# A change to a kernel

A Trainium2 kernel in raw Bass. Each change is traced through the code before it is run; then its result is given, and at the end why.

## The inputs

From the reference program:

~~~python
kernel_name = 'mk_gnn_resnorm_d4_gnn_r32_8bfa0f'
~~~

The reference program's inputs, by name, type and shape:

~~~text
x: float32 [3125, 64]
src: int32 [103125]
dst: int32 [103125]
edge_attr_32: float32 [103125, 32]
edge_weight: float32 [103125]
edge_weight1: float32 [103125, 1]
L0_gnn_W1: float32 [129, 64]
L0_gnn_b1: float32 [64]
L0_gnn_W2: float32 [64, 64]
L0_gnn_b2: float32 [64]
L1_gnn_We: float32 [32, 64]
L1_gnn_be: float32 [64]
L1_gnn_W1: float32 [64, 64]
L1_gnn_b1: float32 [64]
L1_gnn_W2: float32 [64, 64]
L1_gnn_b2: float32 [64]
L1_gnn_eps_gin: float32 []
L1_gnn_gamma: float32 [64]
L1_gnn_beta: float32 [64]
L2_gnn_layer_weights: float32 [4]
~~~

## The kernel

This version passes the check below. Parts that the changes do not touch are left out, as marked.

~~~python
from contextlib import ExitStack
import numpy as np
import concourse.bass as bass
from concourse import mybir
N, F, E, ED = 3125, 64, 103125, 32
P = 128
NB = -(-N // P)
NP = NB * P
SBE = 8 * P
NSB = -(-E // SBE)
EP = NSB * SBE
NT = EP // P
NCODE = NSB + 1
NROW = 16 * -(-NSB // 16)
EPL = NROW * SBE
WIN = 6
STEP = 5
PW = 3
PAIR = 16
LEAD = 4
CH = 512
NCH = N // CH
LASTW = 64
NCOL = NCH * CH + LASTW
NPAIR = NCOL // PAIR
NWIN = PW * NPAIR
TPW = 2
PT = PW * TPW
WE = TPW * P
WQ = NWIN // 6
RES = 9
# ... lines 32 to 38 stand in the diff
TURN_AT = 5
WTS, WTS1, WTSQ = 16 * 3, 16 * 3, 16 * 4
HALF = 96
EPS = 1e-5
ALPHA = 0.1
K2, K3 = 3, 10
KTOT = K2 + K3
CORDER = [0, NCH] + list(range(1, NCH))
NPOS = NCH + 1
NPIECE = NCH * NPC
TINY = float(np.finfo(np.float32).tiny)
C_ALL = 6
C_ACC = 7
V_DST, V_MIN, V_OVER, V_BASE, V_REL, V_CODE, V_WORST = 1, 2, 3, 6, 8, 14, 15
B_NEXT, B_MIN, B_DST, B_WORST, B_EW, B_HI = 1, 2, 3, 4, 5, 6
L_HOLDS, L_ROW0, L_LOW, L_ROWS = 3, 4, 19, 21
WARM = 12
PER, SLICES, PARTS = 5 * P, 5, 3
GT = 2
TILES = ((6, 7), (6, 7))
PER2 = len(TILES[0]) + len(TILES[1])
TABW = PARTS * NB * F // 2
# ... lines 61 to 71 left out
def build(nc, x, src, dst, eattr, ew, ew1, W1_0, b1_0, W2_0, b2_0, We, be, W1_1, b1_1, W2_1, b2_1,
          eps_gin, gamma, beta, lw, xt, src_cols, out):
    f32, i32, bf16 = mybir.dt.float32, mybir.dt.int32, mybir.dt.bfloat16
    ALU, ACT, AX = mybir.AluOpType, mybir.ActivationFunctionType, mybir.AxisListType.X
    ds = bass.ds
    ctx = ExitStack()
    with ctx:
        def sem(name):
            return ctx.enter_context(nc.semaphore(name))
        WORDS = 53200
        arena = ctx.enter_context(nc.sbuf_tensor("arena", [P, WORDS], f32))
        top = [0]
        def take(words):
            at = top[0]
            top[0] += words
            assert top[0] <= WORDS, (top[0], WORDS)
            return at
        def at(start, *shape, parts=P, part0=0):
            n = int(np.prod(shape))
            ap = arena[part0:part0 + parts, start:start + n]
            if len(shape) == 2:
                ap = ap.rearrange("p (a b) -> p a b", b=shape[1])
            if len(shape) == 3:
                ap = ap.rearrange("p (a b c) -> p a b c", b=shape[1], c=shape[2])
            return ap
        o_wres = take(RES * NCOL)
# ... lines 98 to 123 stand in the diff
        o_stage = take(2 * STR * QC)
# ... lines 125 to 131 stand in the diff
        o_rel = take(NSB * 8)
        o_ew = take(NSB * 8)
        o_wrec = take(2 * PT * 4)
        o_base = take(NSB)
        o_idx = take(2 * 8)
        o_lorow = take(NWIN)
        xa = at(o_xa, NB, F)
        aggT = at(o_agg, NP)
        stage = at(o_stage, 2, STR, QC)
        alo = at(o_alo, 2, PT, P)
        outer = at(o_outer, 2, PT, NB * WIN)
        X = at(o_tab, TABW).bitcast(bf16).rearrange("p (a s r f) -> p a s r f", a=SLICES, s=PARTS, f=F)
        SOH = at(o_tab + TABW, GT * SLICES * P // 2).bitcast(bf16).rearrange("p (z a e) -> p z a e", z=GT, e=P)
        codes = at(o_tab + TABW + GT * SLICES * P // 2, 2, GT, P)
# ... lines 146 to 152 stand in the diff
        EAT = at(o_oht, 2, 256)
        WEBD = at(o_qd, 256)
        rel = at(o_rel, NSB * 8)
        ewall = at(o_ew, NSB, 8)
        ewflat = at(o_ew, NSB * 8)
        wrec = at(o_wrec, 2, PT, 4)
        base_row = at(o_base, NSB, parts=1).bitcast(i32)
        idx = at(o_idx, 2, 8).bitcast(i32)
        lo_row = at(o_lorow, NWIN, parts=1).bitcast(i32)
        idxall = at(take(NCODE * 8), NCODE * 8).bitcast(i32)
        t = [o_wres]
        def tmp(words):
            a = t[0]
            t[0] += words
            assert t[0] <= o_iota
            return a
        dstN = at(tmp(SBE), SBE, parts=NROW).bitcast(i32)
        srcN = at(tmp(SBE), SBE, parts=NROW).bitcast(i32)
        ewN = at(tmp(SBE), SBE, parts=NROW)
        ew1N = at(tmp(SBE), SBE, parts=NSB)
        srcI = [at(tmp(SBE), SBE, parts=NROW).bitcast(i32) for _ in range(2)]
        rec = at(tmp(4 * SBE), SBE, 4, parts=NROW)
        dstF = at(tmp(SBE), SBE, parts=NROW)
        dstC = at(tmp(SBE), SBE, parts=NSB)
        bits = at(tmp(SBE), SBE, parts=NSB)
        over = at(tmp(6), 6, parts=NSB)
        bminD = at(tmp(NSB), NSB, parts=NSB)
        bB = at(tmp(NSB), NSB)
        starts = at(tmp(NWIN), NWIN, parts=NSB)
        above = at(tmp(NWIN), NWIN, parts=NSB)
        holds = at(tmp(NWIN), NWIN, parts=NSB)
        edges = at(tmp(2), 2, parts=NSB)
        below = at(tmp(CH), CH, parts=WQ)
        lohi = at(tmp(30), 30, parts=WQ)
# ... lines 187 to 190 left out
        srcT = at(tmp(GT * P), GT, P, parts=NCODE)
        hiT = at(tmp(GT * P), GT, P, parts=NCODE)
        codeT = at(tmp(GT * P), GT, P, parts=NCODE)
        iotaW = at(o_stage, NP)
        genB = [at(o_alo, NCOL), at(o_g, NCOL)]
        genA = [at(o_g + NCOL + P * b, P) for b in range(2)]
        genrec = at(o_tab, NT, 4)
        assert NCOL <= o_tab - o_alo and NCOL + 2 * P <= o_ew - o_g
# ... lines 199 to 212 left out
        o_l1 = o_g
        w1n = at(o_l1, F, parts=F)
        w2n = at(o_l1 + F, HALF, parts=F + 1)
        b1n = at(o_l1 + F + HALF, 1, parts=F)
# ... lines 217 to 221 left out
        x2 = at(take(NB * F), NB, F)
        assert o_lo == o_xa
        o_ring = take(RING * PIECE * CH)
        ring = at(o_ring, RING, PIECE * CH)
        xs = [at(take(NB * F), NB, F) for _ in range(2)]
        comb = at(take(NB * F), NB, F)
        gb = at(take(NB * F), NB, F)
        accS = at(take(3 * CH), 3, CH)
        accL = at(take(P), P)
        post = at(take(4 * F), 4, F)
        nsc = at(take(12 * NB), 12, NB)
        lwt = at(take(16), 16)
        deg_str = at(take((NCH + 1) * STR), NCH + 1, STR)
        banks = [ctx.enter_context(nc.psum_tensor(f"bank{i}", [P, CH], f32)) for i in range(8)]
        psW = [banks[0][:, 0:NB * PAIR], banks[1][:, 0:NB * PAIR]]
        psPre = banks[2]
        psT = banks[4]
        psSeg = banks[5]
        iotaP = banks[7][:, P:2 * P]
        wcols = banks[7][:, 0:PW * WIN]
        dsel = banks[7][:, 32:32 + PT * WIN].rearrange("p (a b) -> p a b", b=WIN)
# ... lines 243 to 255 left out
        s.consts = sem("consts")
# ... lines 257 to 316 left out
        s.flag = sem("flag")
# ... lines 318 to 325 left out
        def layer_signals(layer):
# ... lines 327 to 333 left out
            r.seg = two(f"seg{layer}")
            r.agg = two(f"agg{layer}")
# ... lines 336 to 355 left out
        R = [layer_signals(0), layer_signals(1)]
# ... lines 357 to 359 left out
        def edge_loop(eng, layer, superblock, quarter_end=None, after=None):
            r = R[layer]
            lead = 0 if layer else LEAD
            for i in range(lead):
                superblock(r, i, i // 2, i % 2, None, None, None, None, None, True)
                if after:
                    after(i)
            with eng.Fori(0, NLOOP // 16) as u:
                for q in range(2):
                    with eng.Fori(0, 4) as m:
                        for b in range(2):
                            h = 8 * u + 4 * q + m + lead // 2
                            kh = 8 * u + 4 * q + m + layer * (NLOOP // 2)
                            superblock(r, 2 * h + b, h, b, 2 * kh + b, kh, q, 2 * m + b, u + layer * (NLOOP // 16), True)
                    if quarter_end:
                        quarter_end(2 * u + q + layer * (NLOOP // 8), q, u + layer * (NLOOP // 16))
            for i in range(lead + NLOOP, NSB):
                k = i + NLOOP
                if layer == 0 or k >= NPAIR:
                    k = None
                superblock(r, i, i // 2, i % 2, k, None if k is None else k // 2, None, i - NLOOP, None, i + 1 < NSB)
            if layer == 1 and quarter_end:
                quarter_end(NQ, None, None)
        def by_order(eng, general, ordered):
            is_bad = eng.value_load(flag, min_val=0, max_val=1)
            with eng.If(is_bad > 0):
                general()
            with eng.Else():
                ordered()
# ... lines 389 to 397 left out
        def fetched(h, b):
            return PER2 * h + b * len(TILES[0])
        def following(h, b):
            return (h, 1) if b == 0 else (h + 1, 0)
        def exists(r, i):
            return not isinstance(i, int) or i < (NCODE if r is R[0] else NSB)
# ... lines 404 to 410 left out
        def _(sp):
# ... lines 412 to 421 left out
            sp.wait_ge(s.flag, 1)
# ... lines 423 to 426 left out
            def superblock(r, i, h, b, k, kh, q, mb, qh, more):
                if exists(r, i + 1):
                    load_code(r, i + 1, 1 - b)
                if r is R[0]:
# ... lines 431 to 433 left out
                    for half in range(2):
                        sp.dma_start(QD[(SPAN + 1) * half:(SPAN + 1) * half + SPAN, b, F * half:F * half + F],
                                     d_q[ds(base, SPAN), :]).then_inc(r.qd[b], 16)
# ... lines 437 to 439 left out
                if k is not None:
                    sp.wait_ge(s.low_v, L_ROWS)
                    sp.wait_ge(s.st_rec, 16)
                    for w in range(PW):
                        lo = sp.value_load(lo_row[0:1, ds(PW * k + w, 1)], min_val=0, max_val=EP - WE)
# ... lines 445 to 452 left out
            def ordered0():
                sp.dma_start(codes[:, 0, :, :].rearrange("p z e -> p (z e)"), d_code[0:1, :].to_broadcast([P, GT * P])).then_inc(R[0].code[0], 16)
                edge_loop(sp, 0, superblock)
# ... lines 456 to 458 left out
            def general(r):
                with sp.Fori(0, NSB) as i:
                    sp.wait_ge(r.m_agg, (NCH + 1) * i + 1)
                    sp.dma_start(idx[:, 0, :], rows(src, i)).then_inc(r.m_ld, 16)
                    sp.dma_start(idx[:, 1, :], rows(dst, i)).then_inc(r.m_ld, 16)
                    if r is R[1]:
                        sp.dma_start(EAT[:, 0, :], eattr[:, ds(256 * i, 256)]).then_inc(r.m_ld, 16)
                sp.wait_ge(r.m_agg, (NCH + 1) * NSB + 1)
            def general0():
# ... lines 468 to 477 left out
                general(R[0])
            by_order(sp, general0, ordered0)
# ... lines 480 to 483 left out
            def ordered1():
                sp.dma_start(codes[:, 0, :, :].rearrange("p z e -> p (z e)"), d_code[0:1, :].to_broadcast([P, GT * P])).then_inc(R[1].code[0], 16)
                edge_loop(sp, 1, superblock)
            by_order(sp, lambda: general(R[1]), ordered1)
# ... lines 488 to 526 left out
                    sp.dma_start(out[(NB - 1) * P:N, :], x2[0:N - (NB - 1) * P, NB - 1, :]).then_inc(s.st_out, 16)
            sp.wait_ge(s.st_out, 16 * NPOS)
        @block.gpsimd
        def _(pool):
            g = nc.gpsimd
            g.memset(ident, 0.0).then_inc(s.ident, 1)
            pool.wait_ge(s.ident, 1)
            g.affine_select(out=ident, in_=ident, compare_op=ALU.not_equal, fill=1.0, base=0,
                            pattern=[[-1, P]], channel_multiplier=1).then_inc(s.ident, 1)
            g.memset(ones, 1.0).then_inc(s.ident, 1)
            pool.wait_ge(s.ident, 3)
            g.memset(xT[F:F + 1, :], 1.0).then_inc(s.clear, 1)
            pool.wait_ge(s.clear, 2)
            g.iota(iota, pattern=[[1, P]], base=0, channel_multiplier=0, allow_small_or_imprecise_dtypes=True).then_inc(s.consts, 1)
            pool.wait_ge(s.ld_dst, 16)
            g.tensor_scalar(dstC, dstN[0:NSB, :], float(N - 1), None, ALU.min).then_inc(s.dst_c, 1)
            g.memset(at(o_qd, 2, P), 0.0).then_inc(s.clear, 1)
            g.iota(first, pattern=[[PAIR, 2], [STEP, PW]], base=0, channel_multiplier=2 * PAIR, allow_small_or_imprecise_dtypes=True).then_inc(s.consts, 1)
            g.iota(starts, pattern=[[PAIR, NPAIR], [STEP, PW]], base=0, channel_multiplier=0, allow_small_or_imprecise_dtypes=True).then_inc(s.consts, 1)
            g.iota(qtab0, pattern=[[P, SLICES]], base=0, channel_multiplier=1, allow_small_or_imprecise_dtypes=True).then_inc(s.consts, 1)
            g.iota(wcols0, pattern=[[STEP, PW], [1, WIN]], base=-PAIR, channel_multiplier=0, allow_small_or_imprecise_dtypes=True).then_inc(s.consts, 1)
            g.memset(aggT, 0.0).then_inc(s.consts, 1)
# ... lines 549 to 555 stand in the diff
                                         bass.IndirectOffsetOnAxis(ap=idx[:, b, j:j + 1], axis=0)).then_inc(r.g[b], 16)
            pool.wait_ge(s.flag, 1)
            def general(r):
                with pool.Fori(0, NSB) as i:
                    pool.wait_ge(r.m_ld, 16 * (2 if r is R[0] else 3) * (i + 1))
                    pool.wait_ge(r.m_dst, i + 1)
                    pool.nop(nofuse=True)
                    for j in range(8):
                        g.indirect_dma_start(G[:, 0, j, 0:F], None, d_p if r is R[0] else d_t1,
                                             bass.IndirectOffsetOnAxis(ap=idx[:, 0, j:j + 1], axis=0)).then_inc(r.m_g, 16)
                    if r is R[0]:
                        for j in range(8):
                            g.indirect_dma_start(G[:, 1, j, 0:F], None, d_q,
                                                 bass.IndirectOffsetOnAxis(ap=idx[:, 1, j:j + 1], axis=0)).then_inc(r.m_g, 16)
            def general0():
                pool.wait_ge(s.st_q, 32)
                g.iota(iotaW, pattern=[[1, NP]], base=0, channel_multiplier=0, allow_small_or_imprecise_dtypes=True).then_inc(s.gen_iota, 1)
                general(R[0])
            pool.wait_ge(s.st_p, 32)
            by_order(pool, general0, lambda: edge_loop(pool, 0, superblock))
            pool.wait_ge(s.st_t1, 16)
            by_order(pool, lambda: general(R[1]), lambda: edge_loop(pool, 1, superblock))
            g.memset(accL, 0.0).then_inc(s.consts, 1)
        @block.vector
        def _(v):
            d = nc.vector
            start_rings(v, [s.pair_v, [s.pair_step]] + [x for r in R for x in (r.agg, r.add, [r.m_agg, r.soh])])
            V_IN = [0]
            def prep(ins):
                V_IN[0] += 1
                ins.then_inc(s.prep_v, 1)
                v.wait_ge(s.prep_v, V_IN[0])
            d.memset(w1ab[F:F + 1, :], 0.0).then_inc(s.clear1, 1)
            d.memset(w2p, 0.0).then_inc(s.clear, 1)
            v.wait_ge(s.ld_dst, 16)
            prep(d.tensor_copy(dstF, dstN))
            assert V_IN[0] == V_DST
            v.wait_ge(s.ident, 3)
            line = dstF[0:NSB, :]
            prep(d.tensor_scalar(bminD, ident[0:NSB, 0:NSB], line[:, 0:1], None, ALU.mult))
            assert V_IN[0] == V_MIN
            nxt = banks[4][0:NSB, 128:128 + WE]
            last = SBE - WE
            def unsorted(to, later, shift, earlier, bits_):
                v.wait_ge(s.bad, to)
                d.scalar_tensor_tensor(bits_, later, float(-shift), earlier, ALU.add, ALU.is_lt,
# ... lines 602 to 605 left out
            unsorted(1, line[:, WE:SBE], WIN, dstC[:, 0:last], bits[:, 0:last])
            v.wait_ge(s.bc_t, B_NEXT)
            unsorted(2, nxt, WIN, dstC[:, last:SBE], bits[:, 0:WE])
            d.scalar_tensor_tensor(over[:, 3:4], nxt[:, 0:1], 0.0, dstC[:, SBE - 1:SBE], ALU.add, ALU.is_lt).then_inc(s.bad, 1)
            d.scalar_tensor_tensor(over[:, 4:5], line[:, 0:1], float(SPAN - 1), dstC[:, SBE - 1:SBE], ALU.add, ALU.is_lt).then_inc(s.bad, 1)
            v.wait_ge(s.bad, 5)
            prep(d.tensor_reduce(over[:, 5:6], over[:, 0:5], AX, ALU.max))
            assert V_IN[0] == V_OVER
            prep(d.tensor_copy(edges[:, 1:2], nxt[:, 0:1]))
            v.wait_ge(s.bc_t, B_MIN)
            prep(d.tensor_copy(base_row, banks[5][0:1, 0:NSB]))
            prep(d.tensor_copy(bB, banks[5][:, 0:NSB]))
            assert V_IN[0] == V_BASE
            v.wait_ge(s.bc_t, B_DST)
            for half in range(2):
                prep(d.tensor_tensor(rel.rearrange("p (i k) -> p k i", k=8)[:, 4 * half:4 * half + 4, :],
# ... lines 622 to 625 left out
            prep(d.tensor_copy(srcT, srcN[0:NCODE, :].rearrange("p (q k) -> p k q", k=8)[:, 8 - GT:8, :]))
            prep(d.tensor_scalar(hiT, srcT, float(PER), None, ALU.is_ge))
            for part in range(2, SLICES):
                prep(d.scalar_tensor_tensor(hiT, srcT, float(PER * part), hiT, ALU.is_ge, ALU.add))
            prep(d.scalar_tensor_tensor(codeT, hiT, float(-PER), srcT, ALU.mult, ALU.add))
            assert V_IN[0] == V_CODE
            v.wait_ge(s.bc_t, B_WORST)
            prep(d.tensor_reduce(worst, banks[7][0:1, 0:NSB], AX, ALU.max))
            assert V_IN[0] == V_WORST
            d.tensor_scalar(flag, worst, 0.0, None, ALU.is_gt).then_inc(s.flag, 1)
            v.wait_ge(s.flag, 1)
# ... lines 637 to 665 left out
                    low(d.scalar_tensor_tensor(lohi[:, 18:24], lohi[:, 0:6], float(SBE), lohi[:, 18:24], ALU.mult, ALU.add))
                    low(d.tensor_scalar(lohi[:, 24:30], lohi[:, 18:24], float(-SBE), float(EP - WE), ALU.add, ALU.min))
                    assert V_LOW[0] == L_LOW
                    v.wait_ge(s.low_t, 14)
                    for half in range(2):
                        low(d.tensor_copy(lo_row.rearrange("p (a q) -> p q a", q=6)[:, 3 * half:3 * half + 3, :],
                                          banks[half][0:1, 0:3 * WQ].rearrange("p (q a) -> p q a", a=WQ)))
                    assert V_LOW[0] == L_ROWS
            def halves(x_):
                return x_.rearrange("p (r a) f -> p r a f", a=SLICES)
            def part(z):
                return X[:, :, z, :, :].rearrange("p a r f -> p r a f")
            def rests(layer, whole, rest):
                v.wait_ge(s.tab, 5 * layer + 1)
                d.tensor_tensor(halves(rest), halves(whole), part(0), ALU.subtract).then_inc(s.tab, 1)
                v.wait_ge(s.tab, 5 * layer + 3)
                d.tensor_tensor(halves(rest), halves(rest), part(1), ALU.subtract).then_inc(s.tab, 1)
            rests(0, PQ[:, :, 0:F], rest0)
            v.wait_ge(s.consts, C_ALL)
            def one_hots(r, i, h, b):
                v.wait_ge(r.seg[b], h + 1)
# ... lines 687 to 693 stand in the diff
                n = len(TILES[b])
# ... lines 695 to 700 stand in the diff
                                           ALU.is_equal, ALU.mult).then_inc(r.sel, 1)
                for z, tile in enumerate(TILES[b]):
                    v.wait_ge(r.sel, 2 * fetched(h, b) + z + 1)
                    d.tensor_reduce(G[:, b, tile, 0:F], psY[z].rearrange("p r f -> p f r"), AX, ALU.add).then_inc(r.sel, 1)
            def pair_low(k, kh, b):
                v.wait_ge(s.wrec[b], 16 * PW * (kh + 1))
                v.wait_ge(s.pair_t[b], kh + 1)
                w_ = wrec[:, b]
                bc = lambda f, n: w_[:, :, f:f + 1].to_broadcast([P, PT, n])
                hp, bp = following(kh, b)
                v.wait_ge(s.pair_v[bp], hp + 1)
                v.wait_ge(s.pair_step, 5 * k + 1)
                d.tensor_scalar(wcols, wcols, float(PAIR), None, ALU.add).then_inc(s.pair_step, 1)
                d.tensor_tensor(alo[:, b], bc(0, P), iotaP.unsqueeze(1).to_broadcast([P, PT, P]), ALU.is_equal).then_inc(s.pair_step, 1)
                d.tensor_tensor(hi1, bc(1, NB), iotaP[:, 0:NB].unsqueeze(1).to_broadcast([P, PT, NB]), ALU.is_equal).then_inc(s.pair_step, 1)
            def pair_outer(k, kh, b):
                w_ = wrec[:, b]
                bc = lambda f, n: w_[:, :, f:f + 1].to_broadcast([P, PT, n])
                v.wait_ge(s.pair_step, 5 * k + 1 + 1)
                d.tensor_tensor(dsel.rearrange("p (w t) j -> p w t j", w=PW),
                                w_[:, :, 2:3].rearrange("p (w t) o -> p w t o", w=PW).to_broadcast([P, PW, TPW, WIN]),
                                wcols.rearrange("p (w j) -> p w j", w=PW).unsqueeze(2).to_broadcast([P, PW, TPW, WIN]),
                                ALU.is_equal).then_inc(s.pair_step, 1)
                v.wait_ge(s.pair_step, 5 * k + 4 + 1)
                d.tensor_tensor(dsel, dsel, bc(3, WIN), ALU.mult).then_inc(s.pair_step, 1)
                v.wait_ge(s.pair_step, 5 * k + 5 + 1)
                d.tensor_tensor(outer[:, b].rearrange("p t (c j) -> p t c j", j=WIN),
                                hi1.unsqueeze(3).to_broadcast([P, PT, NB, WIN]),
                                dsel.unsqueeze(2).to_broadcast([P, PT, NB, WIN]), ALU.mult).then_inc(s.pair_v[b], 1)
            def superblock(r, i, h, b, k, kh, q, mb, qh, more):
                base = v.value_load(base_row[0:1, ds(i, 1)], min_val=0, max_val=N - 1)
                if k is not None:
                    pair_low(k, kh, b)
# ... lines 734 to 741 stand in the diff
                if k is not None:
                    pair_outer(k, kh, b)
                if more:
                    select(r, i + 1, hn, bn)
                v.wait_ge(r.seg[b], h + 1 + 1)
                v.wait_ge(r.agg[bn], hn + 1)
                cols = aggT[0:F + 1, ds(base, SPAN)]
                d.tensor_tensor(cols, psSeg[0:F + 1, 64 * b:64 * b + SPAN], cols, ALU.add).then_inc(r.agg[b], 1)
                if exists(r, i + 2):
                    source_one_hot(r, h + 1, b)
            def ordered0():
# ... lines 753 to 759 stand in the diff
                source_one_hot(R[0], 0, 0)
                select(R[0], 0, 0, 0)
                source_one_hot(R[0], 0, 1)
                edge_loop(v, 0, superblock, None, after)
            def gen_block(n, resident):
                steps = 2 * NT + 1
                v.wait_ge(s.gen_step, steps * n + 1)
                d.tensor_scalar(gen_n, gen_n, 1.0, None, ALU.add).then_inc(s.gen_step, 1)
                with v.Fori(0, NT // 2) as h:
                    for b in range(2):
                        v.wait_ge(s.gen_mm[b], NT // 2 * n + h + 1)
                        d.tensor_tensor(genB[b], iotaW[:, 0:NCOL], genrec[:, ds(2 * h + b, 1), 2].to_broadcast([P, NCOL]),
                                        ALU.is_equal).then_inc(s.gen_op[b], 1)
                        v.wait_ge(s.gen_step, steps * n + 4 * h + (2 * b + 2))
                        d.tensor_copy(gen_cur[b], genrec[:, ds(2 * h + b, 1), :].rearrange("p o f -> p (o f)")).then_inc(s.gen_step, 1)
                        v.wait_ge(s.gen_step, steps * n + 4 * h + (2 * b + 3))
                        d.scalar_tensor_tensor(gen_wn[b], gen_cur[b][:, 1:2], gen_n, gen_cur[b][:, 3:4], ALU.is_equal, ALU.mult).then_inc(s.gen_step, 1)
                        v.wait_ge(s.gen_step, steps * n + 4 * h + (2 * b + 4))
                        d.tensor_scalar(genA[b], iota, gen_cur[b][:, 0:1], gen_wn[b], ALU.is_equal, ALU.mult).then_inc(s.gen_op[b], 1)
            def general(r):
                steps = 5 if r is R[0] else 3
                with v.Fori(0, NSB) as i:
                    v.wait_ge(r.m_ld, 16 * (2 if r is R[0] else 3) * (i + 1))
                    v.wait_ge(r.m_agg, (NCH + 1) * i + 1)
                    d.tensor_copy(dcol, idx[:, 1, :]).then_inc(r.m_step, 1)
                    d.tensor_copy(wcol, ewflat[:, ds(8 * i, 8)]).then_inc(r.m_step, 1)
                    d.tensor_scalar(idx[:, 1, :], idx[:, 1, :], NP - 1, None, ALU.min).then_inc(r.m_dst, 1)
                    v.wait_ge(r.m_g, P * (2 if r is R[0] else 1) * (i + 1))
                    g0, g1 = G[:, 0, :, 0:F], G[:, 1, :, 0:F]
                    if r is R[0]:
                        d.tensor_tensor(g0, g0, g1, ALU.add).then_inc(r.m_step, 1)
                        v.wait_ge(r.m_step, steps * i + 3)
                        d.tensor_tensor(g1, w1c.unsqueeze(1).to_broadcast([P, 8, F]), wcol.unsqueeze(2).to_broadcast([P, 8, F]), ALU.mult).then_inc(r.m_step, 1)
                        v.wait_ge(r.m_step, steps * i + 4)
                        d.tensor_tensor(g0, g0, g1, ALU.add).then_inc(r.m_step, 1)
                    else:
                        v.wait_ge(r.m_pre, i + 1)
                        d.tensor_tensor(g0, psPre.rearrange("p (k f) -> p k f", f=F), g0, ALU.add).then_inc(r.m_step, 1)
                    v.wait_ge(r.m_step, steps * i + steps)
                    d.tensor_scalar(g0, g0, 0.0, None, ALU.max).then_inc(r.m_msg, 1)
                    def chunk(c, w_):
                        for k in range(8):
                            v.wait_ge(r.m_mm[k % 2], 4 * (NCH + 1) * i + 4 * c + (k // 2 + 1))
                            d.tensor_tensor(genOH[k % 2][:, 0:w_], iotaW[:, ds(CH * c, w_)], dcol[:, k:k + 1].to_broadcast([P, w_]),
                                            ALU.is_equal).then_inc(r.m_oh[k % 2], 1)
                        for b in range(2):
                            v.wait_ge(r.m_mm[b], 4 * (NCH + 1) * i + 4 * c + 5)
                        v.wait_ge(r.m_agg, (NCH + 1) * i + c + 1)
                        d.tensor_tensor(aggT[:, ds(CH * c, w_)], psSeg[:, 0:w_], aggT[:, ds(CH * c, w_)], ALU.add).then_inc(r.m_agg, 1)
                    chunks(v, chunk)
                v.wait_ge(r.m_agg, (NCH + 1) * NSB + 1)
            def general0():
# ... lines 812 to 823 left out
                general(R[0])
            v.wait_ge(s.ew_c, 2)
            by_order(v, general0, ordered0)
# ... lines 827 to 857 left out
            def ordered1():
                one_hots(R[1], 0, 0, 0)
                source_one_hot(R[1], 0, 0)
                select(R[1], 0, 0, 0)
                source_one_hot(R[1], 0, 1)
                edge_loop(v, 1, superblock)
            by_order(v, lambda: general(R[1]), ordered1)
# ... lines 865 to 937 left out
            def post_chunks(k, old, new, steps):
                for t_, c in enumerate(CORDER):
# ... lines 940 to 945 left out
                    if t_ or not isinstance(k, int) or k:
                        v.wait_ge(s.comb_v if steps is step2 else s.xs_v, NPOS * k + t_)
                    if steps is step2:
# ... lines 949 to 1026 left out
        def _(act):
# ... lines 1028 to 1030 left out
            act.dma_start(w1ab[0:F, 0:F], W1_0[0:F, :]).then_inc(s.ld_wts1, 16)
            act.dma_start(w1ab[0:F, F:P], W1_0[F:2 * F, :]).then_inc(s.ld_wts1, 16)
            act.wait_ge(s.clear1, 1)
            act.dma_start(w1ab[F:F + 1, F:P], b1_0.rearrange("(o f) -> o f", o=1)).then_inc(s.ld_wts1, 16)
            act.wait_ge(s.clear, 3)
            for b in range(2):
                for half in range(2):
                    row = (SPAN + 1) * half + SPAN
# ... lines 1039 to 1041 left out
            for q in range(2):
                act.dma_start(first2[0:1, q:q + 1], lw[0:1].rearrange("(o k) -> o k", o=1)).then_inc(s.stg[q], 16)
# ... lines 1044 to 1058 left out
                             banks[2 + half][:, 0:4 * NSB].rearrange("p (k i) -> p k i", i=NSB), ACT.Copy).then_inc(s.ew_c, 1)
            act.wait_ge(s.bc_t, B_HI)
            a.activation(hiS, banks[5][:, 0:GT * NSB].rearrange("p (z i) -> p z i", z=GT), ACT.Copy).then_inc(s.hi_c, 1)
            def casts(layer, rest):
                act.wait_ge(s.tab, 5 * layer + 2)
                cast(1, rest)
                if layer == 0:
                    store_q(16, NB)
                act.wait_ge(s.tab, 5 * layer + 4)
                cast(2, rest)
            casts(0, rest0)
            act.wait_ge(s.prep_v, V_DST)
            a.activation(rec[:, :, 2], dstF, ACT.Copy).then_inc(s.rec_c, 1)
            act.wait_ge(s.ld_ew, 16)
            a.activation(rec[:, :, 3], ewN, ACT.Copy).then_inc(s.rec_c, 1)
            act.dma_start(xa, x.rearrange("(a p) f -> p a f", p=P)).then_inc(s.ld_x, 16)
            act.dma_start(beB, be.rearrange("(o f) -> o f", o=1).to_broadcast([P, F])).then_inc(s.ld_wts, 16)
            def product_copy(r, h, b):
                act.wait_ge(r.tr[b], h + 1 + 1)
                act.wait_ge(r.pre[b], h + 1)
                a.activation(OHT[:, b, :], psT[0:2 * (SPAN + 1), :], ACT.Copy).then_inc(r.trc[b], 1)
# ... lines 1080 to 1090 stand in the diff
                if k is not None:
                    act.wait_ge(s.pair_t[b], kh + 1 + 1)
                    prod = psW[b].rearrange("p (c j) -> p c j", j=PAIR)
                    if q is not None:
                        act.wait_ge(s.stg[q], 16 * qh + 16)
                        a.activation(Wres[:, :, ds(PAIR * k, PAIR)], prod[:, 0:RES, :], ACT.Copy).then_inc(s.pair_e[b], 1)
                        a.activation(stage[:, q, :, ds(PAIR * mb, PAIR)], prod[:, RES:NB, :], ACT.Copy).then_inc(s.pair_e[b], 1)
                    else:
                        a.activation(Wres[:, :, PAIR * k:PAIR * k + PAIR], prod[:, 0:RES, :], ACT.Copy).then_inc(s.pair_e[b], 1)
                        a.activation(W6[:, :, PAIR * mb:PAIR * mb + PAIR], prod[:, RES:NB, :], ACT.Copy).then_inc(s.pair_e[b], 1)
            def quarter_end(Q, q, qh):
                if q is None:
                    return
                act.wait_ge(s.pair_e[0], 8 * Q + 8 + 1)
                act.wait_ge(s.pair_e[1], 8 * Q + 8 + 1)
                act.dma_start(d_w[:, ds(Q, 1), :, :].rearrange("p o a e -> p o (a e)"),
                              stage[:, q:q + 1, :, :].rearrange("p o a e -> p o (a e)")).then_inc(s.stg[q], 16)
            def norm(v_sem, v_at, y, tmp_, sc, a_sem):
                act.wait_ge(v_sem, v_at)
                a.activation(tmp_, y, ACT.Square).then_inc(a_sem, 1)
                act.wait_ge(v_sem, v_at + 2)
# ... lines 1112 to 1117 left out
            def ordered(layer):
                act.wait_ge(s.ld_idx, 16)
                for b in range(2):
                    indices(R[layer], b, b)
                if layer == 0:
                    product_copy(R[layer], 0, 0)
                edge_loop(act, layer, superblock, quarter_end, None if layer else after)
# ... lines 1125 to 1145 left out
            act.wait_ge(s.flag, 1)
            by_order(act, general0, lambda: ordered(0))
# ... lines 1148 to 1152 left out
            by_order(act, lambda: act.nop(nofuse=True), lambda: ordered(1))
# ... lines 1154 to 1212 left out
        def _(pe):
            t = nc.tensor
            start_rings(pe, [s.pair_t, s.gen_mm] + [x for r in R for x in ((r.pre, r.tr, r.seg, r.m_mm) if r is R[0] else (r.pre, r.seg, r.m_mm))])
# ... lines 1216 to 1222 left out
            def by_edge(bank, rows_, sem_):
                for k in range(8):
                    last = t.transpose(banks[bank + k // 4][:, NSB * (k % 4):NSB * (k % 4) + NSB],
                                       rows_.rearrange("p (q k) -> p k q", k=8)[:, k, :], ident[0:NSB, 0:NSB])
# ... lines 1227 to 1231 left out
            for g4 in range(7):
                if g4 >= 2:
                    pe.wait_ge(s.pq_c, g4 - 1)
                for n in range(4 * g4, min(4 * g4 + 4, NB)):
                    last = t.matmul(banks[2 + g4 % 2][:, P * (n % 4):P * (n % 4) + P], xT[0:F + 1, P * n:P * n + P],
                                    w1ab[0:F + 1, :], start=True, stop=True)
# ... lines 1238 to 1248 left out
            def transposes(r, h, b):
                hp, bp = (h, 1) if b == 0 else (h + 1, 0)
                pe.wait_ge(r.oh[b], 2 * h + 2)
                for j in range(4):
                    last = t.transpose(psT[0:2 * (SPAN + 1), P * j:P * j + P],
                                       OH[:, b, 2 * j:2 * j + 2, :].rearrange("p k c -> p (k c)"), ident)
                last.then_inc(r.tr[b], 1)
            def products(r, h, b):
                pe.wait_ge(r.add[b], h + 1)
                if r is R[0]:
                    pe.wait_ge(r.trc[b], h + 1)
                    pe.wait_ge(r.qd[b], 32 * (h + 1))
                    for j in range(4):
                        last = t.matmul(psPre[:, P * j:P * j + P], OHT[:, b, P * j:P * j + P], QD[:, b, :], start=True, stop=True)
                else:
                    pe.wait_ge(r.ea[b], 16 * (h + 1))
                    for j in range(2):
                        last = t.matmul(psPre[:, 2 * P * j:2 * P * j + 2 * P], EAT[:, b, P * j:P * j + P], WEBD, start=True, stop=True)
                last.then_inc(r.pre[b], 1)
            def gather(r, i, b):
                pe.wait_ge(r.soh, i + 1 + 1)
                for g in range(len(TILES[b])):
                    for a_ in range(SLICES):
                        for z in range(PARTS):
                            last = t.matmul(psY[g], SOH[:, g, a_, :], X[:, a_, z, :, :], start=a_ == z == 0, stop=a_ == SLICES - 1 and z == PARTS - 1)
                    last.then_inc(r.y, 1)
            def superblock(r, i, h, b, k, kh, q, mb, qh, more):
                hn, bn = following(h, b)
                if more and r is R[0]:
                    pe.wait_ge(r.trc[b], h + 1)
                    transposes(r, hn, bn)
                pe.wait_ge(r.relu[b], h + 1)
# ... lines 1281 to 1287 stand in the diff
                    products(r, hn, bn)
                if k is not None:
                    pe.wait_ge(s.pair_v[b], kh + 1 + 1)
                    pe.wait_ge(s.pair_e[b], 2 * kh + 1)
                    prod = psW[b].rearrange("p (c j) -> p c j", j=PAIR)
                    for w in range(PW):
                        for j in range(TPW):
                            last = t.matmul(prod[:, :, STEP * w:STEP * w + WIN], alo[:, b, TPW * w + j, :],
                                            outer[:, b, TPW * w + j, :].rearrange("p (c j) -> p c j", j=WIN), start=j == 0, stop=j == TPW - 1)
                    last.then_inc(s.pair_t[b], 1)
                if exists(r, i + 2):
                    gather(r, i + 2, b)
            def after(i):
                each = lambda x_, q: x_.rearrange("p (a q) -> p q a", q=6)[:, q, :]
                if i == 0:
                    pe.wait_ge(s.low_v, L_HOLDS)
                    for q in range(6):
                        last = t.matmul(banks[0][0:WQ, q:q + 1], each(above, q), ones[0:NSB, :], start=True, stop=True)
                    last.then_inc(s.low_t, 1)
                if i == 1:
                    for q in range(6):
                        for half in range(2):
# ... lines 1310 to 1317 left out
            def ordered(layer):
# ... lines 1319 to 1324 left out
                edge_loop(pe, layer, superblock, None, None if layer else after)
                pe.wait_ge(R[layer].agg[0], NSB // 2 + 1 + 1)
                pe.wait_ge(R[layer].agg[1], NSB // 2 + 1)
# ... lines 1328 to 1343 left out
            def general(r):
                with pe.Fori(0, NSB) as i:
                    if r is R[1]:
                        pe.wait_ge(r.m_ld, 48 * (i + 1))
                        for j in range(2):
                            last = t.matmul(psPre[:, 2 * P * j:2 * P * j + 2 * P], EAT[:, 0, P * j:P * j + P], WEBD, start=True, stop=True)
                        last.then_inc(r.m_pre, 1)
                    pe.wait_ge(r.m_msg, i + 1)
                    pe.nop(nofuse=True)
                    def chunk(c, w_):
                        pe.wait_ge(r.m_agg, (NCH + 1) * i + c + 1)
                        for k in range(8):
                            pe.wait_ge(r.m_oh[k % 2], 4 * (NCH + 1) * i + 4 * c + (k // 2 + 1))
                            beside = ones if r is R[0] else wcol[:, k:k + 1]
                            t.matmul(psSeg[0:F, 0:w_], G[:, 0, k, 0:F], genOH[k % 2][:, 0:w_], start=k == 0, stop=k == 7)
                            t.matmul(psSeg[F:P, 0:w_], beside.to_broadcast([P, F]), genOH[k % 2][:, 0:w_],
                                     start=k == 0, stop=k == 7).then_inc(r.m_mm[k % 2], 1)
                    chunks(pe, chunk)
                pe.wait_ge(r.m_agg, (NCH + 1) * NSB + 1)
            def general0():
# ... lines 1364 to 1369 left out
                general(R[0])
            pe.wait_ge(s.flag, 1)
            by_order(pe, general0, lambda: ordered(0))
# ... lines 1373 to 1380 left out
            by_order(pe, lambda: general(R[1]), lambda: ordered(1))
# ... lines 1382 to 1488 left out
~~~

## The check

Each version is built for the chip and then run in the instruction-level simulator with its race detector on. The run must end, and the outputs must be finite and agree with the reference within bounds. A version can fail by a data race, a semaphore race, a deadlock, NaN or inf, wrong values, a read of memory that it has not written, or a refusal by the build. The simulator fills memory that was never written with NaN and refuses most reads of bytes that still belong to an earlier tile. The race detector takes semaphore waits and drains, with what follows from them, as order. Queue order serves between TensorE's matmuls and transposes, except in the row-tile case below; on another engine it does not order a compute instruction's write after an earlier compute instruction's read, whatever the distance. It also counts as data races, when nothing orders them, two engines on one PSUM bank and 32-partition quadrant, reads included; two matmuls from different row tiles of one tiling mode into one bank and quadrant; and two Pool instructions in which different Q7 cores both read or both write the same 16 partitions, the cores being counted from each operand's start partition. A wait on an engine's compute instruction covers its earlier compute instructions. Most reads of SBUF or PSUM bytes last written under another tensor's name are refused, padding included.

## Change 1, to the kernel above

~~~diff
--- before.py
+++ after.py
@@ -32,7 +32,7 @@
 STR = NB - RES
 QC = 128
 SPAN = 47
-FG = 80
+FM = F + 1
 PIECE = 4
 NPC = STR // PIECE
 RING = 6
@@ -98,26 +98,24 @@
         o_w6 = take(STR * LASTW)
         o_iota = take(P)
         o_ident = take(P)
-        o_w1ab = take(P)
         o_w2 = take(HALF)
         o_be = take(F)
         o_hi1 = take(PT * NB)
-        o_small = take(111)
+        o_small = take(32)
         o_lo = top[0]
         Wres = at(o_wres, RES, NCOL)
         W6 = at(o_w6, STR, LASTW)
         iota = at(o_iota, P)
         ident = at(o_ident, P)
-        w1ab = at(o_w1ab, P)
         w2p = at(o_w2, HALF)
         beB = at(o_be, F)
         hi1 = at(o_hi1, PT, NB)
         ones = at(o_small, 1)
         first = at(o_small + 1, 6, parts=WQ)
-        wcols0 = at(o_small + 25, PW * WIN)
-        first2 = at(o_small + 105, 2)
-        flag = at(o_small + 107, 1, parts=1).bitcast(i32)
-        worst = at(o_small + 108, 1, parts=1)
+        wcols0 = at(o_small + 7, PW * WIN)
+        first2 = at(o_small + 25, 2)
+        flag = at(o_small + 27, 1, parts=1).bitcast(i32)
+        worst = at(o_small + 28, 1, parts=1)
         onesM = ones.to_broadcast([P, P])
         o_xa = take(NB * F)
         o_agg = take(NP)
@@ -125,7 +123,8 @@
         o_alo = take(2 * PT * P)
         o_outer = take(2 * PT * NB * WIN)
         o_tab = take(3760)
-        o_g = take(2 * 8 * FG)
+        o_g = take(2 * 8 * F)
+        o_m = take(2 * 8 * FM)
         o_oh = take(2 * 8 * (SPAN + 1))
         o_oht = take(2 * 4 * P)
         o_qd = take(2 * P)
@@ -146,7 +145,9 @@
         hiS = at(o_tab + TABW + GT * (SLICES * P // 2 + 2 * P), GT, NSB)
         qtab0 = at(o_tab + TABW + GT * (SLICES * P // 2 + 2 * P + NSB), SLICES)
         assert TABW + GT * (SLICES * P // 2 + 2 * P + NSB) + SLICES <= 3760 and NB * P == SLICES * PER
-        G = at(o_g, 2, 8, FG)
+        G = at(o_g, 2, 8, F)
+        M = at(o_m, 2, 8, FM)
+        w1ab = at(o_g, P)
         OH = at(o_oh, 2, 8, SPAN + 1)
         OHT = at(o_oht, 2, 4 * P, parts=2 * (SPAN + 1))
         QD = at(o_qd, 2, P, parts=2 * (SPAN + 1))
@@ -549,7 +550,7 @@
             def superblock(r, i, h, b, k, kh, q, mb, qh, more):
                 table = d_p if r is R[0] else d_t1
                 pool.wait_ge(r.idx[b], h + 1)
-                pool.wait_ge(r.seg[b], h + 1)
+                pool.wait_ge(r.add[b], h + 1)
                 pool.nop(nofuse=True)
                 for j in range(TILES[b][0]):
                     g.indirect_dma_start(G[:, b, j, 0:F], None, table,
@@ -687,7 +688,7 @@
                 d.tensor_tensor(OH[:, b, :, 0:SPAN],
                                 rel[:, ds(8 * i, 8)].unsqueeze(2).to_broadcast([P, 8, SPAN]),
                                 iotaP[:, 0:SPAN].unsqueeze(1).to_broadcast([P, 8, SPAN]), ALU.is_equal).then_inc(r.oh[b], 1)
-                beside = OH[:, b][:, :, SPAN:SPAN + 1] if r is R[0] else G[:, b, :, F:F + 1]
+                beside = OH[:, b][:, :, SPAN:SPAN + 1] if r is R[0] else M[:, b, :, F:F + 1]
                 d.tensor_copy(beside, ewflat[:, ds(8 * i, 8)].unsqueeze(2)).then_inc(r.oh[b], 1)
             def source_one_hot(r, h, b):
                 v.wait_ge(r.code[b], 16 * (h + 1))
@@ -695,6 +696,7 @@
                 d.tensor_tensor(SOH[:, 0:n], codes[:, b, GT - n:GT].unsqueeze(2).to_broadcast([P, n, SLICES, P]),
                                 qtab.unsqueeze(1).unsqueeze(3).to_broadcast([P, n, SLICES, P]), ALU.is_equal).then_inc(r.soh, 1)
             def select(r, i, h, b):
+                v.wait_ge(r.add[b], h + 1)
                 for z, tile in enumerate(TILES[b]):
                     v.wait_ge(r.y, fetched(h, b) + z + 1)
                     d.scalar_tensor_tensor(psY[z], iota[:, 0:SLICES].unsqueeze(2).to_broadcast([P, SLICES, F]), hiS[:, tile - 8 + GT, ds(i, 1)], psY[z],
@@ -734,8 +736,8 @@
                 v.wait_ge(r.sel, 2 * fetched(h, b) + 2 * len(TILES[b]))
                 v.wait_ge(r.pre[b], h + 1 + 1)
                 v.wait_ge(r.g[b], 16 * TILES[b][0] * (h + 1))
-                rows_ = G[:, b, :, 0:F]
-                d.tensor_tensor(rows_, psPre.rearrange("p (k f) -> p k f", f=F), rows_, ALU.add).then_inc(r.add[b], 1)
+                v.wait_ge(r.seg[b], h + 1)
+                d.tensor_tensor(M[:, b, :, 0:F], psPre.rearrange("p (k f) -> p k f", f=F), G[:, b], ALU.add).then_inc(r.add[b], 1)
                 hn, bn = following(h, b)
                 if more:
                     one_hots(r, i + 1, hn, bn)
@@ -753,7 +755,7 @@
                 prep(d.tensor_copy(wcols, wcols0))
                 prep(d.tensor_copy(iotaP, iota))
                 for b in range(2):
-                    prep(d.memset(G[:, b, :, F:F + 1], 1.0))
+                    prep(d.memset(M[:, b, :, F:F + 1], 1.0))
                 prep(d.tensor_copy(qtab, qtab0))
                 v.wait_ge(s.hi_c, 1)
                 one_hots(R[0], 0, 0, 0)
@@ -1080,11 +1082,12 @@
             def indices(r, i, b):
                 a.activation(idx[:, b, :], idxall[:, ds(8 * i, 8)], ACT.Copy).then_inc(r.idx[b], 1)
             def superblock(r, i, h, b, k, kh, q, mb, qh, more):
+                if exists(r, i + 2):
+                    act.wait_ge(r.g[b], 16 * TILES[b][0] * (h + 1))
+                    indices(r, i + 2, b)
                 act.wait_ge(r.add[b], h + 1 + 1)
-                rows_ = G[:, b, :, 0:F]
+                rows_ = M[:, b, :, 0:F]
                 a.activation(rows_, rows_, ACT.Relu).then_inc(r.relu[b], 1)
-                if exists(r, i + 2):
-                    indices(r, i + 2, b)
                 hn, bn = following(h, b)
                 if more and r is R[0]:
                     product_copy(r, hn, bn)
@@ -1281,7 +1284,7 @@
                 pe.wait_ge(r.oh[b], 2 * h + 2)
                 pe.wait_ge(r.agg[b], h + 1)
                 for j in range(8):
-                    last = t.matmul(psSeg[0:F + 1, 64 * b:64 * b + SPAN], G[:, b, j, 0:F + 1], OH[:, b, j, 0:SPAN],
+                    last = t.matmul(psSeg[0:F + 1, 64 * b:64 * b + SPAN], M[:, b, j, :], OH[:, b, j, 0:SPAN],
                                     start=j == 0, stop=j == 7)
                 last.then_inc(r.seg[b], 1)
                 if more:
~~~

### Trace

1. The diff, hunk by hunk.
 - FG = 80 becomes FM = F + 1 = 65.
 - `o_w1ab` is removed, `o_small` goes from 111 to 32, and `wcols0`, `first2`, `flag` and `worst` move within it.
 - `o_g` goes from 1280 to 1024 words, and `o_m` (1040 words) is new.
 - G becomes 64 wide, M is 65 wide, and `w1ab` sits at `o_g`.
 - The Pool gather waits on `r.add[b]` instead of `r.seg[b]`.
 - The layer 1 ew column goes to M.
 - `select` gains a wait on `r.add[b]`.
 - The message add reads G and psPre, writes M, and waits on `r.seg[b]`.
 - The ones column is set in M.
 - ACT refills `idx` earlier, after a wait on `r.g[b]`, and Relu runs on M.
 - The segment matmul reads M.

2. Space, in words. NB=25, NP=3200, NSB=101, NCODE=102, NCOL=3136, NWIN=588, PT=6, STR=16.
 - 28224+1024+128+128+96+64+150+32 = 29846 = `o_lo` = `o_xa`.
 - Adding 1600+3200+4096+1536+1800+3760 gives `o_g` = 45838.
 - `o_m` = 46862, `o_oh` = 47902, `o_oht` = 48670, `o_qd` = 49694, `o_rel` = 49950, `o_ew` = 50758, `o_wrec` = 51566.
 - `o_base` = 51614, `o_idx` = 51715, `o_lorow` = 51731, `idxall` = 52319 to 53135.
 - 53135 ≤ 53200, so 65 words (260 bytes) are free and the assert holds.

3. Small constants: `ones` 0, `first` 1 to 6, `wcols0` 7 to 24, `first2` 25 and 26, `flag` 27, `worst` 28. All are disjoint and inside 32.

4. Does `w1ab` at `o_g` meet a gather? Its printed readers are the PE matmuls of the p and q tables. Pool runs `pool.wait_ge(s.st_p, 32)` before either path, and `general0` also waits on `st_q`. The vector's first `select` into G needs `r.y`, which comes from PE after its table matmuls in program order. Tiles 6 and 7 of G start at word 384 of the buffer, past the 128 words of `w1ab`. This closes.

5. Does the gather for i overwrite G still being read? G[b] has one reader, the vector add of i-2. Rings start at 1, so `add[0]` is h+2 after superblock 2h. Pool at i=2 (h=1) waits for 2, reached by the add of i=0. At i=50 (h=25) it waits for 26, from i=48. At i=100 it waits for 51, from i=98. `select(r, i+1, hn, bn)` waits `add[bn]` ≥ hn+1, the add of i-1, which the vector issued earlier. No cycle appears.

6. M: the add of i overwrites what the segment matmul of i-2 read. `v.wait_ge(r.seg[b], h + 1)` is met by that matmul, which itself waited on Relu of i-2. `one_hots` writes column 64 after the same kind of wait, and PE waits on `r.oh[b]` and `r.relu[b]`. The layer 0 ones come from `prep`, which precedes the first one-hot. All 65 columns are written before the first read.

7. `idx`: ACT waits `r.g[b]` ≥ 96(h+1) before overwriting `idx[:, b]` for i+2. The gathers of i have landed by then: i=0 gives 96, i=50 gives 96·26, i=98 gives 96·50. This order depends on gathers already issued for i, whose `idx` was written two superblocks earlier. No deadlock.

8. The later buffers also move, because `o_lo` fell by 207 while everything after M rose relative to `o_lo`. x2 is taken just before `assert o_lo == o_xa`. The reset of `top` is in left-out lines 217 to 221. The assert, and the fact that another 22636 words could not fit above 53135, both point to a reset to `o_lo`. Offsets from `o_lo`: x2 0, ring 1600 to 13888, xs to 17088, comb to 18688, gb to 20288, accS to 21824, `accL` 21824 to 21952.

9. What lay under `accL` before? The old layout had `idxall` at offsets 21689 to 22505, so `accL` covered its words 135 to 262, the rows for superblocks 16 to 32. ACT had used those long before the end of layer 1.

10. What lies under it now? Relative to 29846, `base_row` is 21768 to 21869, `idx` 21869 to 21885 and `lo_row` 21885 to 22473. `accL`, absolute 51670 to 51798, covers `base_row[56:101]`, all of `idx`, and `lo_row[0:67]`.

11. Who writes `accL`, and when? `g.memset(accL, 0.0).then_inc(s.consts, 1)` follows directly after Pool's layer 1 `by_order`, with no wait between. Pool's last superblock, i=100 (h=50, b=0), waits `idx[0]` ≥ 51 and `add[0]` ≥ 51, which the add of i=98 meets. It issues six gathers and reaches the memset.

12. Which reads remain open? Vector still runs superblocks 99 and 100, and each starts with `v.value_load(base_row[0:1, ds(i, 1)], ...)`. Words 99 and 100 are at offsets 21867 and 21868, inside `accL`. Nothing makes Pool wait for those loads: the i=98 add precedes both. In fact the vector's i=100 add waits for `r.g[0]` from the gathers that Pool has only just issued.

13. `idx` gives a second conflict. The six gathers of i=100 take `idx[:, 0, j:j+1]` as offsets and are awaited only by ACT and Vector through `r.g`, never by Pool before its memset. The Trainium skill's GPSIMD page says that consecutive Pool instructions are not a barrier between Q7 cores, so issue order does not protect offsets still being read. Even setting `idx` aside, `base_row` stands.

14. `lo_row`: the final reads on SP are for k = 192 to 195, words 576 to 587, outside the 67 covered. That part closes. `lwt` and `deg_str`, offsets 22508 to 22636, used to lie past `idxall` and now lie inside it (22473 to 23289). Their writers are in left-out lines, so nothing is concluded there.

15. Weighing: the new M and G handshakes hold. The forecast failure is the moved overlay. Pool's unguarded memset of `accL` is unordered with Vector's reads of `base_row[99]` and `[100]` and with the last gathers' offsets in `idx`. A race detector that goes by order reports this whatever the timing. The remaining doubt is the unseen reset of `top`.

Verdict before the run: it fails with a data race (chance of passing: 13 in 100).

### Result

The version failed with a data race.

~~~text
RaceCondition: Single-core race (core 0)
WRITE(arena) without proper synchronization with prior op READ(arena) that updates g1_0 to 4816, but this WRITE only waited on g1_0 >= 4800.
Prior Instruction I-2103 :  PL DMACopy out=[dt.float32@arena_set+45838:[[53200, 128], [1, 64]]] in=[dt.float32@d_t1_set:[[64, 3200], [1, 64]], dt.int32@arena_set+51715:[[53200, 128], [1, 1]], R[Pool_last_index_2101]] queue=qPoolDynamic mode=Copy oob_is_err=True cce_op=AluOpType.bypass single_packet=False ant_dge_precooked=False  update:S[g1_0]+=16
Current Instruction I-2120 :  PL Memset out=[dt.float32@arena_set+51670:[[53200, 128], [1, 128]]] mode=Const constant=0  update:S[consts]++1
~~~

## Trying a fix

Steps 12 and 13 found this fault. In the message, offset word 51715 is `idx`, inside the 51670 memset of `accL`; the gather raises `g1_0` to 4816, but Pool holds only 4800. Waiting for Vector's final aggregate covers both conflicts; `general` needs its own final wait.

~~~diff
--- before.py
+++ after.py
@@ -569,4 +569,5 @@
                             g.indirect_dma_start(G[:, 1, j, 0:F], None, d_q,
                                                  bass.IndirectOffsetOnAxis(ap=idx[:, 1, j:j + 1], axis=0)).then_inc(r.m_g, 16)
+                pool.wait_ge(r.m_agg, (NCH + 1) * NSB + 1)
             def general0():
                 pool.wait_ge(s.st_q, 32)
@@ -576,5 +577,8 @@
             by_order(pool, general0, lambda: edge_loop(pool, 0, superblock))
             pool.wait_ge(s.st_t1, 16)
-            by_order(pool, lambda: general(R[1]), lambda: edge_loop(pool, 1, superblock))
+            def ordered1():
+                edge_loop(pool, 1, superblock)
+                pool.wait_ge(R[1].agg[0], NSB // 2 + 1 + 1)
+            by_order(pool, lambda: general(R[1]), ordered1)
             g.memset(accL, 0.0).then_inc(s.consts, 1)
         @block.vector
~~~

The count 52 on `agg[0]` is reached by Vector's add of superblock 100, after its last `base_row` load and its wait for all gathers. None of that needs the memset, so no cycle arises, and no space is added. The remaining risk is a second fault behind this one: `post`, `nsc`, `lwt` and `deg_str` also moved over `lo_row` and `idxall`, and their writers are left out. Passing is likely, not certain. Chance of passing: 77 in 100.

The patched version passed the check.

The run confirms that the final `agg[0]` wait cures the race on the ordered path; the patched version was not run on a chip. It gives up the overlap of the memset with the end of superblock 100; `add[0]` ≥ 52 already follows Vector's last base load and all gathers. The run took the ordered path, so the wait in `general` is built but unproven. No further place to mend shows.

## Why change 1 failed

The rule is that an engine's compute write must be ordered, by semaphore waits or drains and what follows from them, after the completion of earlier reads of its bytes, also where the reads are compute instructions or DMAs that the same engine, other than TensorE, issued; it follows from the race detector's rule as printed in the check. Before the change `accL` lay on `idxall` rows 16 to 32, which ACT had copied before the `r.idx[0]` count that Pool awaited.

A chip could be harmed: the GPSIMD page says Q7 cores run ahead independently, so others may zero offsets still in use, and Vector may load a zeroed base. Such harm was not run.

The trace in hindsight. The forecast was right. One detail of step 13 is false: ACT does not wait for the gathers of i=100, because its wait on `r.g[b]` stands under `if exists(r, i + 2)`, and 102 is not below 101. Only Vector awaits them through `r.g`, and the conclusion stands.

Step 13 named the reported pair; steps 10 and 11 supplied the overlap and the missing wait. Step 12's `base_row` race was not in the message; the `agg[0]` wait orders it too, so the patched version lacks it.

Step 8 rested on left-out lines for the reset of `top`. The printed 51670 settles it, and 45838 and 51715 confirm step 2's sums for `o_g` and `o_idx`. Step 14 left `lwt` and `deg_str` open; the patched version passed with both still there.

The trace did not examine the other branch: after `general(R[1])` the same memset followed gathers that Pool did not await. The patched version adds a wait there.

To carry over. When buffer sizes change under an overlay that reuses memory, recompute which live buffers each later-phase tensor now covers. For its first writer, check that waits or drains order it after the last uses of each, including offsets read by DMAs still in flight.
